# A change to a kernel

A Trainium2 kernel in raw Bass. Each change is traced through the code before it is run; then its result is given, and at the end why.

## The inputs

From the reference program:

~~~python
kernel_name = 'mk_xattn_ffn_d2_seqx_r4_0da4d4'
~~~

The reference program's inputs, by name, type and shape:

~~~text
x: float32 [16, 112, 256]
ctx_1024: float32 [16, 375, 256]
L0_xattn_Wqkv: float32 [256, 768]
L0_xattn_bqkv: float32 [768]
L0_xattn_Wqkv_aux: float32 [256, 768]
L0_xattn_bqkv_aux: float32 [768]
L0_xattn_Wo: float32 [256, 256]
L0_xattn_bo: float32 [256]
L0_xattn_g: float32 [16]
L0_ffn_W1: float32 [8, 256, 512]
L0_ffn_b1: float32 [8, 512]
L0_ffn_W2: float32 [8, 512, 256]
L0_ffn_b2: float32 [8, 256]
L0_ffn_Wr: float32 [256, 8]
L0_ffn_br: float32 [8]
L1_xattn_Wk: float32 [256, 256]
L1_xattn_Wv: float32 [256, 256]
L1_xattn_bv: float32 [256]
L1_xattn_Wq: float32 [256, 256]
L1_xattn_bq: float32 [256]
L1_xattn_Wo: float32 [256, 256]
L1_xattn_bo: float32 [256]
L1_ffn_Wg: float32 [256, 16]
L1_ffn_w1: float32 [16, 256, 1024]
L1_ffn_w2: float32 [16, 1024, 256]
~~~

## The kernel

This version passes the check below. Parts that the changes do not touch are left out, as marked.

~~~python
import math
from contextlib import ExitStack
import concourse.bass as bass
from concourse import mybir
F32 = mybir.dt.float32
BF16 = mybir.dt.bfloat16
I32 = mybir.dt.int32
ALU = mybir.AluOpType
ACT = mybir.ActivationFunctionType
AX = mybir.AxisListType.X
B, T, D = 16, 112, 256
S = 375
H, DH = 16, 16
KC, NC = 125, 3
CHUNKS = ((0, 128), (128, 128), (256, S - 256))
KV = S + T
# ... lines 17 to 19 left out
NT = len(TERMS_Q)
QK = NT * DH
ROWS = QK + 6
HG = 4
P = 128
E0, F0 = 8, 512
# ... lines 26 to 33 left out
K_WORDS = H * KV // 2
STACK = K_WORDS + H * T // 2
# ... lines 36 to 69 left out
    def real(self):
        return self.looped() or 0 <= self.c < self.n
# ... lines 72 to 88 left out
def program(nc, a, out):
    with ExitStack() as ctx:
# ... lines 91 to 94 left out
        def sem(name):
            handle = nc.alloc_semaphore(name=name)
            if g.phase_sems is not None:
                g.phase_sems.append(handle)
            return handle
# ... lines 100 to 102 left out
        def keep_busy(to, times):
            for _ in range(times):
                nc.tensor.matmul(to[:, 0:P], g.ident[:, :], g.ident[:, :], start=True, stop=True)
        g.sb, g.sem, g.dram, g.keep_busy = sb, sem, dram, keep_busy
        g.psum = ctx.enter_context(nc.psum_tensor("psum", [P, 8, 512], F32))
        g.bank = [g.psum[:, k, :] for k in range(8)]
        g.xs = sb("xs", [T, B, D])
# ... lines 110 to 123 left out
        g.s_w0 = sem("experts0_loaded")
        g.s_w2 = sem("experts0_down_loaded")
        g.s_qk = sem("qk_loaded")
        g.s_vo = sem("vo_loaded")
        g.s_biases = sem("biases_loaded")
        g.s_b1 = sem("b1_loaded")
        g.s_b2 = sem("b2_loaded")
        g.s_zero = sem("sorted_cleared")
# ... lines 132 to 134 left out
        g.s_made = [sem(f"made_loaded{p}") for p in range(2)]
        g.s_rows = [sem(f"rows_loaded{p}") for p in range(2)]
# ... lines 137 to 139 left out
        g.s_ring1 = [sem(f"w1_loaded{k}") for k in range(4)]
        g.s_ring2 = [sem(f"w2_loaded{k}") for k in range(4)]
# ... lines 142 to 155 left out
def ffn0_views(g):
# ... lines 157 to 168 left out
    g.b2 = part(E0 * D, "p (e d) -> p e d", e=E0)
def attention0(nc, a, g_):
    sem, dram, psum, bank, xs, ident, ident16 = g_.sem, g_.dram, g_.psum, g_.bank, g_.xs, g_.ident, g_.ident16
    neg_half, eps = g_.neg_half, g_.eps
    with ExitStack() as phase:
# ... lines 174 to 191 left out
        g_wide = early([P, H])
        inv_gate = early([P, 2, H])
        gate = early([P, 2, H])
# ... lines 195 to 202 left out
        k_parts = [early([P, 3, 2, KV], BF16) for p in range(2)]
        q_parts = [sb(f"q_parts{p}", [P, 3, 2, T], BF16) for p in range(2)]
        k_rest = early([P, 2, KV])
        q_rest = sb("q_rest", [P, 2, T])
        k_stack = [g_.stacks[0:ROWS, p, 0:K_WORDS].bitcast(BF16).rearrange("r (h n) -> r h n", h=H) for p in range(3)]
        q_stack = [g_.stacks[0:ROWS, p, K_WORDS:STACK].bitcast(BF16).rearrange("r (h n) -> r h n", h=H) for p in range(3)]
        k_flat = [k_stack[p].rearrange("r h n -> r (h n)") for p in range(3)]
        q_flat = [q_stack[p].rearrange("r h t -> r (h t)") for p in range(3)]
        v = [early([P, NC + 1, H, 2 * DH]) for p in range(2)]
        neg_max = sb("neg_max", [T, 2, H])
        max_rest = sb("max_rest", [T, 2, H])
        max_parts = sb("max_parts", [T, 2, 3, H], BF16)
        mt = sb("mt", [QK, T], BF16)
        probs = [sb(f"probs{k}", [P, 4, T]) for k in range(PROBS - 2)] + [early([P, 4, T]) for k in range(2)]
        pv = [sb(f"pv{u}", [P, 2, 2, T]) for u in range(2)]
        inv_sum = [sb(f"inv_sum{u}", [T, H]) for u in range(2)]
# ... lines 219 to 221 left out
        sides = normed[0:ROWS, :, :, :].rearrange("t g s d -> t (g s d)").bitcast(BF16)[:, 0:KV]
        bv = [probs[o][0:T, :, :].rearrange("t j q -> t (j q)")[:, 0:D] for o in range(2)]
        bv_mix, bv_t = mixed_rows[:, :, :].rearrange("t u d -> t (u d)"), mixed
        g_.b1_rows = early([E0 * (F0 // P), P])
        r = router0(nc, g_, phase, bank[4], lambda n: bank[3 if n.c >= LATE else 5][0:T, 0:E0])
        bias_rows = r.rows[0][0:3, 0:D]
        bias_turned = r.rows[1][0:3, 0:D].rearrange("r (a n) -> r a n", a=2)
        nexts_i = sb("nexts_i", [1, E0], I32)
        def slot(k, n):
            return w_p[0:1, k // 6, k // 2 % 3, k % 2, 0:n]
        sizes = dict(tile_no=TILES, edges=ROW_TILES, regions=E0, one_row=E0, taken=E0, tiles_of=E0, tiles_to=E0,
                     owner=TILES, start=TILES, local=TILES, inside=TILES, offset=TILES)
        table = {name: slot(k, n) for k, (name, n) in enumerate(sizes.items())}
        passed = k_rest[0:1, 0, 0:TILES * E0].rearrange("t (j e) -> t j e", e=E0)
        ends = k_rest[0:1, 1, 0:TILES * E0].rearrange("t (j e) -> t j e", e=E0)
        over = k_rest[0:1, 0, 2 * P:2 * P + E0 * ROW_TILES].rearrange("t (e r) -> t e r", e=E0)
        PAD = P + 2 * T
        def pad(engine, experts):
            engine.wait_ge(s["nexts_ready"], 1)
            empty = g_.empty[0:PAD // 4, :].rearrange("p (o n) -> p o n", o=1).broadcast_to((PAD // 4, 4, ROW0))
            for e in experts:
                at = engine.value_load(nexts_i[0:1, e:e + 1], min_val=0, max_val=E0 * REGION - PAD)
                places = g_.sorted0[bass.ds(at, PAD), :].rearrange("(o p) n -> p o n", o=4)
                engine.dma_start(places, empty).then_inc(s["padded"], 16)
        s = {n: sem(n) for n in """consts wk_loaded w_loaded wv_loaded w_made bias_made bias_mm bias_ready x0_loaded x1_loaded x2_loaded x3_loaded x5_loaded bias_loaded out_loaded o_loaded sides_made sides_ready
            g_limit g_exp gate_step inv_gate_ready bv_mix bv_mm bv_t c_mm c_ready
            ln_stats_ready ln_mv_ready ln_eps_ready ln_rstd_ready xn_ready xc_ready
            xt_mm ct_mm xt_ready ct_ready v01_mm v23_mm v_ready qk_mm ka0_mm ka1_mm
            high_done rest_done mid_done low_done scored max_done msplit mt_mm mt_ready
            logits_mm exp_done pv_done pv_out turned_mm inverted scaled mixed_made mixed_mm mixed_ready wo_mm x1_ready
            dve_turns pool_turns sp_turns
            table_made totals nexts_ready padded table_step b1_mm b1_made""".split()}
        s_spill = [sem(f"ct_spilled{p}") for p in range(2)]
        s_ctx = [sem(f"ctx_loaded{p}") for p in range(2)]
        s_stack = [sem(f"stack_ready{p}") for p in range(3)]
        s_mr = [sem(f"max_ready{p}") for p in range(2)]
        block = phase.enter_context(nc.Block(no_gpsimd_drain=True))
        def home(b):
            return 4 if b.c == 1 else 0
        def side(n):
            return 4 if n.c == 0 else 0
        def copy_queries(engine, b, part):
            for t in range(NT):
                if TERMS_Q[t] == part:
                    engine.dma_start(q_stack[b.third][t:QK:NT, :, :], q_parts[b.parity][:, part, :, :]).then_inc(s_stack[b.third], 16)
        @block.sync
        def _(sp):
            def load_context(n):
                rows = a["ctx_1024"][n.at()]
                whole = rows[:, 0:2 * P, :].rearrange("o (c k) d -> k (o c) d", k=P)
                sp.dma_start(ctx_in[n.parity][:, 0:2, :], whole).then_inc(s_ctx[n.parity], 16)
                sp.dma_start(ctx_in[n.parity][0:CHUNKS[2][1], 2, :], rows[:, 2 * P:S, :].rearrange("o k d -> k (o d)")).then_inc(s_ctx[n.parity], 16)
            sp.dma_start(xs[:, 0, :], a["x"][0]).then_inc(s["x0_loaded"], 16)
            load_context(Item(0, 0, B))
            sp.dma_start(bias_rows[0:2, :], a["L0_xattn_bqkv"][0:2 * D].rearrange("(r n) -> r n", r=2)).then_inc(s["bias_loaded"], 16)
            sp.dma_start(bias_rows[2:3, :], a["L0_xattn_bqkv_aux"][D:2 * D].rearrange("(r n) -> r n", r=1)).then_inc(s["bias_loaded"], 16)
            sp.dma_start(xs[:, 1, :], a["x"][1]).then_inc(s["x1_loaded"], 16)
            def load_rows(first, end, done):
                sp.dma_start(xs[:, first:end, :], a["x"][first:end].rearrange("b t d -> t b d")).then_inc(s[done], 16)
            def load_expert(e):
                to_1 = g_.w1[:, e.at(), :, :].rearrange("p o k f -> p (o k) f")
                sp.dma_start(to_1, a["L0_ffn_W1"][e.at()].rearrange("o (k p) f -> p (o k) f", p=P)).then_inc(g_.s_w0, 16)
            def copy_keys(b, part):
# ... lines 285 to 297 stand in the diff
                sp.dma_start(g_.ct_dram[b.at()].rearrange("o p a n -> p (o a) n"), ct[b.parity][:, :, :]).then_inc(s_spill[b.parity], 16)
            def step(b):
                if (b + 1).real() and b.c != 1:
                    if b.c >= 1:
                        sp.wait_ge(s["ct_mm"], b.count())
                        sp.sem_inc(s["sp_turns"], 1)
                    load_context(b + 1)
                if b.c == 0:
                    sp.dma_start(xs[:, 2, :], a["x"][2]).then_inc(s["x2_loaded"], 16)
                    load_sides()
                    sp.wait_ge(s["ct_mm"], 1)
                    sp.sem_inc(s["sp_turns"], 1)
                    load_context(b + 2)
                    spill(b)
                if b.c == 3:
                    load_rows(FEW, B, "x5_loaded")
                if b.real():
                    if (b - 3).real():
                        sp.wait_ge(s["logits_mm"], (b - 3).count(16, 16))
                    sp.wait_ge(s["high_done"], b.count(6, 5))
                    copy_queries(sp, b, 0)
                    sp.wait_ge(s["high_done"], b.count(6, 6))
                    copy_keys(b, 0)
                    sp.wait_ge(s["low_done"], b.count(2, 1))
                    copy_queries(sp, b, 1)
                    copy_queries(sp, b, 2)
                    sp.wait_ge(s["mid_done"], b.count(2, 2))
                    copy_keys(b, 1)
                    sp.wait_ge(s["low_done"], b.count(2, 2))
# ... lines 327 to 332 stand in the diff
                    load_expert(b - FIRST)
                if b.c == FIRST + E0:
                    sp.wait_ge(r.own["emptied"], 2)
                    sp.dma_start(g_.sorted0[E0 * REGION:E0 * REGION + P, :], g_.empty[:, :]).then_inc(g_.s_zero, 16)
            def load_down(first, end):
                for e in range(first, end):
                    sp.dma_start(g_.w2[:, e, :, :], a["L0_ffn_W2"][e].rearrange("(k p) d -> p k d", p=P)).then_inc(g_.s_w2, 16)
            def load_later(b):
                if b.c == B + 1:
                    sp.wait_ge(s["logits_mm"], 16 * (B - 2))
                    sp.wait_ge(s_mr[(B - 2) % 2], 16 * (1 + (B - 2) // 2))
                    load_down(0, E0 // 2)
                if b.c == 4:
                    for b_, n in ((g_.bq, "L1_xattn_bq"), (g_.bv, "L1_xattn_bv")):
                        for k in range(2):
                            sp.dma_start(b_[:, k:k + 1], a[n][k * P:(k + 1) * P].rearrange("(p o) -> p o", o=1)).then_inc(g_.s_biases, 16)
                    sp.dma_start(g_.row[:, :], a["L1_xattn_bo"].rearrange("(o n) -> o n", o=1).broadcast_to((T, D))).then_inc(g_.s_biases, 16)
                    sp.dma_start(g_.wg[:, :, :], a["L1_ffn_Wg"].rearrange("(k p) e -> p k e", p=P)).then_inc(g_.s_biases, 16)
                    sp.dma_start(g_.b1_rows, a["L0_ffn_b1"].rearrange("e (f p) -> (e f) p", p=P)).then_inc(g_.s_b1, 16)
                if b.c == B + 2:
                    pad(sp, range(0, 5))
                if b.c == B + 3:
                    sp.wait_ge(s["logits_mm"], 16 * B)
# ... lines 356 to 362 stand in the diff
            unrolled_steps(sp, whole_step)
            for p in range(2):
                sp.wait_ge(s_spill[p], 16 * B // 2)
            sp.wait_ge(g_.s_w0, 16 * E0)
            sp.wait_ge(g_.s_zero, 16)
        @block.gpsimd
        def _(pool):
            def ln(b):
                pool.wait_ge(s["ln_mv_ready"], b.count(1, 1))
                nc.gpsimd.tensor_tensor(ln_rstd[:, 0:1], ln_mv[:, 1:2], eps[0:T, :], ALU.add).then_inc(s["ln_eps_ready"], 1)
                pool.wait_ge(s["ln_eps_ready"], b.count(1, 1))
                nc.gpsimd.tensor_tensor(ln_rstd[:, 1:2], ln_rstd[:, 0:1], neg_half[0:T, :], ALU.pow).then_inc(s["ln_rstd_ready"], 1)
            pool.memset(neg_half[:, :], -0.5).then_inc(s["consts"], 1)
            pool.memset(eps[:, :], EPS).then_inc(s["consts"], 1)
            pool.memset(ident[:, :], 0.0).then_inc(s["consts"], 1)
            pool.memset(ident16[:, :], 0.0).then_inc(s["consts"], 1)
            pool.wait_ge(s["consts"], 4)
            for m in (ident, ident16):
                pool.affine_select(out=m[:, :], in_=m[:, :], compare_op=ALU.not_equal, fill=1.0, base=0,
                                   pattern=[[-1, P]], channel_multiplier=1).then_inc(s["consts"], 1)
            ln(Item(0, 0, B))
            pool.wait_ge(s["ln_rstd_ready"], 1)
            own, other = sides[QK:ROWS, S:KV], sides[QK:ROWS, 0:S]
            pool.memset(sides[QK:ROWS, :], 0.0).then_inc(s["sides_made"], 1)
            pool.wait_ge(s["sides_made"], 1)
            pool.affine_select(out=other, in_=other, compare_op=ALU.is_ge, fill=1.0, base=-3,
                               pattern=[[0, S]], channel_multiplier=1).then_inc(s["sides_made"], 1)
            pool.affine_select(out=own, in_=own, compare_op=ALU.is_ge, fill=1.0, base=2,
                               pattern=[[0, T]], channel_multiplier=-1).then_inc(s["sides_made"], 1)
            pool.wait_ge(s["sides_made"], 3)
            r.constants(pool)
            r.empty_rows(pool, g_.empty)
            def add_c(b):
                pool.wait_ge(s["xn_ready"], b.count(1, 1))
                row = xs[:, b.at(), :].rearrange("t o d -> t (o d)")
                nc.gpsimd.tensor_tensor(row, row, c_wide[:, :], ALU.add).then_inc(s["xc_ready"], 1)
            def step(b):
# ... lines 400 to 403 left out
                if (b - 2).real():
                    if not b.looped() and b.c == 2:
                        pool.wait_ge(s["c_ready"], 1)
# ... lines 407 to 430 left out
        def _(act):
            of_x, of_aux = (a[name].rearrange("(a p) n -> p a n", p=P) for name in ("L0_xattn_Wqkv", "L0_xattn_Wqkv_aux"))
            act.dma_start(w_aux[:, :, 0:D], of_aux[:, :, D:2 * D]).then_inc(s["wk_loaded"], 16)
            act.dma_start(w_x[:, :, 0:2 * D], of_x[:, :, 0:2 * D]).then_inc(s["w_loaded"], 16)
            act.wait_ge(s["consts"], 4)
            nc.scalar.copy(mt[:, 0:1], eps[0:QK, :])
            act.dma_start(w_aux[:, :, D:2 * D], of_aux[:, :, 2 * D:3 * D]).then_inc(s["wv_loaded"], 16)
            act.dma_start(w_x[:, :, 2 * D:3 * D], of_x[:, :, 2 * D:3 * D]).then_inc(s["wv_loaded"], 16)
            g_row = a["L0_xattn_g"].rearrange("(o h) -> o h", o=1)
            act.dma_start(g_wide[:, :], g_row.broadcast_to((P, H))).then_inc(s["out_loaded"], 16)
            for o, name in enumerate(("L0_xattn_bqkv", "L0_xattn_bqkv_aux")):
                row = a[name][2 * D:3 * D].rearrange("(o n) -> o n", o=1)
                act.dma_start(bv[o], row.broadcast_to((T, D))).then_inc(s["out_loaded"], 16)
            bo = a["L0_xattn_bo"].rearrange("(o n) -> o n", o=1)
            act.dma_start(wo[:, :, :], a["L0_xattn_Wo"].rearrange("(a p) n -> p a n", p=P)).then_inc(s["o_loaded"], 16)
            act.dma_start(c_wide[:, :], bo.broadcast_to((T, D))).then_inc(s["o_loaded"], 16)
# ... lines 447 to 451 left out
            def maxima_out(n):
# ... lines 453 to 455 left out
                nc.scalar.copy(mt[:, :], bank[side(n) + 3][0:QK, 256:256 + T // 2].bitcast(BF16)).then_inc(s["mt_ready"], 1)
                act.wait_ge(s["mt_ready"], n.count(1, 1))
                act.dma_start(q_stack[n.third][QK:ROWS, :, :], mt[:, :]).then_inc(s_mr[n.parity], 16)
# ... lines 459 to 461 left out
            def step(b):
# ... lines 463 to 497 left out
                if (b - 1).real():
                    n = b - 1
                    act.wait_ge(s["v01_mm"], n.count(1, 1))
                    nc.scalar.copy(v[n.parity][:, 0:2, :, 0:DH],
                                   bank[home(b)][:, :].rearrange("p (c h d) -> p c h d", c=2, h=H)).then_inc(s["v_ready"], 1)
                if (b - 4).real() and (b - 2).real():
                    r.copy_in(act, b - 4)
                if (b - 1).real():
                    act.wait_ge(s["v23_mm"], n.count(1, 1))
                    last_rows = CHUNKS[2][1]
                    nc.scalar.copy(v[n.parity][0:last_rows, 2, :, 0:DH],
                                   bank[home(b) + 1][0:last_rows, 0:D].rearrange("p (h d) -> p h d", h=H)).then_inc(s["v_ready"], 1)
                    nc.scalar.copy(v[n.parity][0:T, 3, :, 0:DH],
                                   bank[home(b) + 1][0:T, D:2 * D].rearrange("p (h d) -> p h d", h=H)).then_inc(s["v_ready"], 1)
# ... lines 512 to 514 left out
                if b.real():
                    if (b - 2).real():
                        act.wait_ge(s_stack[(b - 2).third], (b - 2).turn(192, 192, 3))
                    if not b.looped() and b.c == 0:
                        act.wait_ge(s["bias_ready"], 1)
# ... lines 520 to 522 left out
                    for h in range(2):
                        for o, high in enumerate((k_parts[b.parity][:, 0, h, S:KV], q_parts[b.parity][:, 0, h, :])):
# ... lines 525 to 532 left out
        def _(dve):
            def ln(b):
                if b.c in (0, 1, 2, 3, FEW):
                    dve.wait_ge(s[f"x{b.c}_loaded"], 16)
                row = xs[:, b.at(), :].rearrange("t o d -> t (o d)")
# ... lines 538 to 547 left out
            def heads_inside():
                for o, raw in ((2, w_aux[:, :, 0:D]), (0, w_x[:, :, 0:D]), (1, w_x[:, :, D:2 * D])):
                    if o == 2:
                        dve.wait_ge(s["wk_loaded"], 16)
                    if o == 0:
                        dve.wait_ge(s["bias_loaded"], 32)
                        nc.vector.tensor_copy(bias_turned[:, :, :].rearrange("r a (d h) -> r a d h", d=DH),
                                              bias_rows[:, :].rearrange("r (h a d) -> r a d h", a=2, d=DH)).then_inc(s["bias_made"], 1)
                        dve.wait_ge(s["w_loaded"], 16)
                    for c in range(2):
                        nc.vector.tensor_copy(w_p[:, c, o, :, :].rearrange("p a (d h) -> p a d h", d=DH),
                                              raw[:, c, :].rearrange("p (h a d) -> p a d h", a=2, d=DH)).then_inc(s["w_made"], 1)
                dve.wait_ge(s["bias_mm"], 1)
                nc.vector.tensor_copy(bias_t[:, :, :], bank[7][:, 0:6].rearrange("p (a o) -> p a o", a=2)).then_inc(s["bias_ready"], 1)
            heads_inside()
            def limit():
                dve.wait_ge(s["out_loaded"], 16 * 3)
                nc.vector.tensor_scalar(g_wide[:, :], g_wide[:, :], -80.0, 80.0, ALU.max, ALU.min).then_inc(s["g_limit"], 1)
            def gates():
                dve.wait_ge(s["g_exp"], 2)
                nc.vector.tensor_scalar(inv_gate[:, :, :], inv_gate[:, :, :], 1.0, None, ALU.add).then_inc(s["inv_gate_ready"], 1)
                dve.wait_ge(s["inv_gate_ready"], 1)
                nc.vector.reciprocal(gate[:, :, :], inv_gate[:, :, :]).then_inc(s["gate_step"], 1)
                dve.wait_ge(s["gate_step"], 1)
                for o in range(2):
                    row = bv[o].rearrange("t (h d) -> t h d", h=H)
                    wide = gate[0:T, o, :].rearrange("t (h o) -> t h o", o=1).broadcast_to((T, H, DH))
                    nc.vector.tensor_tensor(row, row, wide, ALU.mult).then_inc(s["gate_step"], 1)
                dve.wait_ge(s["gate_step"], 3)
                nc.vector.tensor_tensor(bv_mix[:, :], bv[0], bv[1], ALU.add).then_inc(s["bv_mix"], 1)
                for p in range(2):
                    for c in range(NC + 1):
# ... lines 580 to 585 stand in the diff
                dve.sem_inc(s["dve_turns"], 1)
                turned = bank[6 + u][0:T, :].rearrange("t (k d) -> t k d", k=H)
                nc.vector.reciprocal(inv_sum[u][:, :].rearrange("t (k o) -> t k o", o=1), turned[:, :, DH:DH + 1]).then_inc(s["inverted"], 1)
                dve.wait_ge(s["inverted"], n.count(2, u + 1))
                nc.vector.tensor_tensor(normed[:, :, :, :].rearrange("t g s (j d) -> t (g s j) d", d=DH), turned[:, :, 0:DH],
                                        inv_sum[u][:, :].rearrange("t (k o) -> t k o", o=1).broadcast_to((T, H, DH)), ALU.mult).then_inc(s["scaled"], 1)
                dve.wait_ge(s["scaled"], n.count(2, u + 1))
                nc.vector.tensor_tensor(mixed_rows[:, u, :].rearrange("t (g d) -> t g d", g=2), normed[:, :, 0, :], normed[:, :, 1, :],
                                        ALU.add).then_inc(s["mixed_made"], 1)
            def lay_out():
                step, vec = s["table_step"], nc.vector
                def wide(name, rows, to):
                    pattern = "t (o e) -> t o e" if rows else "t (j o) -> t j o"
                    return table[name].rearrange(pattern, o=1).broadcast_to(to)
                dve.wait_ge(s["totals"], 2)
                vec.tensor_copy(table["taken"], bank[7][0:1, 0:E0]).then_inc(step, 1)
                dve.wait_ge(step, 1)
                vec.tensor_tensor(over, wide("taken", False, (1, E0, ROW_TILES)), wide("edges", True, (1, E0, ROW_TILES)),
# ... lines 604 to 609 left out
                vec.tensor_tensor(passed, wide("tiles_to", True, (1, TILES, E0)), wide("tile_no", False, (1, TILES, E0)),
# ... lines 611 to 613 left out
                vec.tensor_tensor(ends, passed, wide("tiles_to", True, (1, TILES, E0)), ALU.mult).then_inc(step, 1)
# ... lines 615 to 632 left out
            def rest_qk(b):
                for h in range(2):
                    for o, (rest, high) in enumerate(((k_rest[:, h, S:KV], k_parts[b.parity][:, 0, h, S:KV]), (q_rest[:, h, :], q_parts[b.parity][:, 0, h, :]))):
# ... lines 636 to 638 left out
            def constant():
                dve.wait_ge(s["o_loaded"], 32)
                dve.wait_ge(s["c_mm"], 1)
                nc.vector.tensor_tensor(c_wide[:, :], bank[3][0:T, 0:D], c_wide[:, :], ALU.add).then_inc(s["c_ready"], 1)
            def step(b):
                for k in range(8):
                    if (b - 2).real():
# ... lines 646 to 653 left out
                        nc.vector.tensor_reduce(neg_max[:, 1, h:h + 2], psum[0:T, pair:pair + 2, S:KV], AX, ALU.max, negate=True).then_inc(s["max_done"], 1)
                    if (b - 4).real() and not (b - 2).real():
                        if k == 1 and b.c != B + 3:
                            r.stats(dve, b - 4, xs, s["x1_ready"])
                        if k == 5:
                            r.norm(dve, b - 4, xs)
                if (b - 2).real():
                    n = b - 2
                    dve.wait_ge(s["max_done"], n.count(8, 8))
                    if (n - 1).real():
                        dve.wait_ge(s["mt_mm"], n.count())
                    nc.vector.tensor_copy(max_parts[:, :, 0, :], neg_max[:, :, :]).then_inc(s["msplit"], 1)
                    dve.wait_ge(s["msplit"], n.count(4, 1))
                    nc.vector.tensor_tensor(max_rest[:, :, :], neg_max[:, :, :], max_parts[:, :, 0, :], ALU.subtract).then_inc(s["msplit"], 1)
                    dve.wait_ge(s["msplit"], n.count(4, 2))
                    nc.vector.tensor_copy(max_parts[:, :, 1, :], max_rest[:, :, :]).then_inc(s["msplit"], 1)
                    dve.wait_ge(s["msplit"], n.count(4, 3))
                    nc.vector.tensor_tensor(max_parts[:, :, 2, :], max_rest[:, :, :], max_parts[:, :, 1, :], ALU.subtract).then_inc(s["msplit"], 1)
                if (b - 4).real() and (b - 2).real():
# ... lines 673 to 680 stand in the diff
                if b.c == 1:
                    gates()
                if (b - 4).real():
                    r.choose(dve, b - 4, r.bias[:, :])
                if b.real():
                    if (b - 1).real():
                        dve.wait_ge(s["low_done"], b.count(2))
                    dve.wait_ge(s["high_done"], b.count(6, 1))
                    rest_k(b, 1)
                if (b - 4).real() and b.c != B + 2:
                    r.place_rows(dve, b - 4)
                    r.place_done(b - 4)
                if b.real():
                    dve.wait_ge(s["high_done"], b.count(6, 5))
                    rest_qk(b)
                    dve.wait_ge(s["high_done"], b.count(6, 6))
                    rest_k(b, 0)
# ... lines 698 to 707 left out
                if (b - 3).real():
# ... lines 709 to 711 left out
                    row = xs[:, n.at(), :].rearrange("t o d -> t (o d)")
                    nc.vector.tensor_tensor(row, bank[1][0:T, 0:D], row, ALU.add).then_inc(s["x1_ready"], 1)
                if b.c == B + 2:
                    r.stats(dve, b - 3, xs, s["x1_ready"])
# ... lines 716 to 727 left out
        def _(pe):
            pe.wait_ge(s["consts"], 6)
            g_.keep_busy(bank[6], 10)
            def turn_bias():
                pe.wait_ge(s["bias_made"], 1)
                for h in range(2):
                    last = nc.tensor.transpose(bank[7][:, 3 * h:3 * h + 3], bias_turned[:, h, :], ident[0:3, 0:3])
                last.then_inc(s["bias_mm"], 1)
# ... lines 736 to 740 left out
            def constant_row():
                pe.wait_ge(s["bv_t"], 1)
                pe.wait_ge(s["o_loaded"], 32)
# ... lines 744 to 756 left out
            def max_scores(n, k):
# ... lines 758 to 769 left out
                for j in range(2):
                    h = 2 * k + j
                    rows = min(P, (H - h) * T)
                    last = nc.tensor.matmul(bank[side(n) + 2 - 2 * (k % 2) + j][0:rows, 0:KV], q_flat[n.third][0:QK, h * T:h * T + rows],
                                            k_stack[n.third][0:QK, h, :], start=True, stop=True)
                last.then_inc(s["scored"], 1)
            def logits(n, k):
# ... lines 777 to 785 left out
                for j in range(4):
                    h = 4 * g + j
                    first = h * KV + lo
                    wide = min(P, H * KV - first)
                    last = nc.tensor.matmul(bank[4 + k % 2][0:wide, j * T:(j + 1) * T], k_flat[n.third][:, first:first + wide],
# ... lines 791 to 800 left out
                    col = (2 * (g % 2) + o) * T
                    last = nc.tensor.matmul(bank[6 + g // 2][32 * j:32 * j + 32, col:col + T], v[n.parity][0:keys, chunk, h, :],
                                            probs[k % PROBS][0:keys, j, :], start=(c <= 1), stop=(c == 0 or c == 3))
                last.then_inc(s["pv_done"], 1)
            def total(n):
                pe.wait_ge(r.s["placing"], n.count(3, 1))
                to = bank[7 if n.c == B - 1 else 2]
                nc.tensor.matmul(to[0:1, 0:E0], r.ones[:, 0:1], g_.acc[1 - n.parity][:, :], start=True, stop=True).then_inc(s["totals"], 1)
            def turn_context(b, h):
                for c, (lo, keys) in enumerate(CHUNKS):
                    last = nc.tensor.transpose(bank[home(b) + 1 + h][:, lo:lo + keys], ctx_in[b.parity][0:keys, c, h * P:(h + 1) * P],
                                               ident[0:keys, 0:keys])
                return last
            def keys_of(b, h):
                for a_ in range(2):
                    last = nc.tensor.matmul(bank[home(b) + (0, 3)[h]][:, 0:S], w_p[:, a_, 2, h, :], ct[b.parity][:, a_, :],
                                            start=(a_ == 0), stop=(a_ == 1))
# ... lines 818 to 824 stand in the diff
                logits(n, 1)
            def slots(b):
                n, ahead = b - 3, b - 2
                def keys(first, end):
                    if n.real():
                        for k in range(first, end):
                            logits(n, k)
                def maxima(first, end):
                    if ahead.real():
                        for k in range(first, end):
                            max_scores(ahead, k)
                def sums(first, end):
                    if n.real():
                        for k in range(first, end):
                            values(n, k)
                if n.c == B - 2:
                    first_logits(n)
                if n.c == 0:
# ... lines 843 to 885 left out
            def turn_maxima(n):
                pe.wait_ge(s["msplit"], n.count(4, 4))
                pe.wait_ge(s["max_done"], n.count(8, 8))
                nc.tensor.transpose(bank[side(n) + 3][0:QK, 256:256 + T // 2].bitcast(BF16), max_parts[:, :, :, :].rearrange("t s k h -> t (s k h)"),
                                    ident16[0:T, 0:T]).then_inc(s["mt_mm"], 1)
            def third_step(b):
# ... lines 892 to 902 left out
                values_of(v_n, 0)
                values_of(v_n, 1)
                max_scores(n, 2)
                pe.wait_ge(s["ct_ready"], b.count(2, 1))
                values_of(v_n, 2)
                max_scores(n, 3)
                values_of(v_n, 3)
                max_scores(n, 4)
                constant_row()
                max_scores(n, 5)
                pe.wait_ge(s["c_ready"], 1)
                keys_of(b, 1)
                max_scores(n, 6)
                pe.wait_ge(s["ct_ready"], b.count(2, 2))
                queries_of(b, 0)
                max_scores(n, 7)
                queries_of(b, 1)
# ... lines 920 to 925 stand in the diff
                    return
                slots(b)
                if b.real():
                    if (b - 2).real():
                        pe.wait_ge(s["max_done"], (b - 2).count(8, 7))
                    pe.wait_ge(s_ctx[b.parity], b.turn(32, 32))
                    turn_context(b, 1)
                if (b - 4).real() and not (b - 2).real():
                    r.turn(pe, b - 4, ident)
                if b.real():
                    pe.wait_ge(s["xn_ready"], b.count(1, 1))
                    if (b - 2).real():
                        pe.wait_ge(s["max_done"], (b - 2).count(8, 8))
                    turn_rows(b)
                    turn_context(b, 0).then_inc(s["ct_mm"], 1)
                    if b.c == 0:
                        turn_bias()
                if (b - 2).real():
                    turn_maxima(b - 2)
                if (b - 3).real():
                    turn(b - 3, 0)
                    turn(b - 3, 1)
# ... lines 948 to 954 stand in the diff
                        pe.wait_ge(s["wv_loaded"], 32)
                    if b.real():
                        pe.wait_ge(s["xt_ready"], b.count(1, 1))
                        pe.wait_ge(s["ct_ready"], b.count(2, 1))
                    else:
                        pe.wait_ge(s["max_done"], (b - 2).count(8, 8))
                    values_of(n, 0)
                    values_of(n, 1)
                    values_of(n, 2)
                    if (b - 4).real():
                        r.turn(pe, b - 4, ident)
                    values_of(n, 3)
                elif (b - 2).real():
                    r.turn(pe, b - 4, ident)
                if (b - 4).real():
                    r.score(pe, b - 4)
                if (b - 3).real():
                    turn_back(b - 3, 0)
                    if b.c > B:
                        g_.keep_busy(bank[2], 2)
# ... lines 975 to 977 left out
                    if b.c > B + 1:
                        g_.keep_busy(bank[2], 2)
                if b.real():
# ... lines 981 to 984 left out
                    if b.c == 0:
                        pe.wait_ge(s["w_made"], 2)
                    keys_of(b, 1)
                    if b.c == 0:
                        pe.wait_ge(s["w_made"], 6)
# ... lines 990 to 1007 left out
                if (b - 4).real() and not b.real():
                    if b.c == B + 3:
                        g_.keep_busy(bank[6], 4)
# ... lines 1011 to 1013 left out
                    if b.c == B:
                        g_.keep_busy(bank[2], 4)
                    if b.c == B + 1:
                        total(b - 4)
                    if b.c == B + 2:
                        pe.wait_ge(g_.s_b1, 16)
                        nc.tensor.transpose(bank[0][:, 0:E0 * (F0 // P)], g_.b1_rows[:, :], ident[0:E0 * (F0 // P), 0:E0 * (F0 // P)]).then_inc(s["b1_mm"], 1)
                        g_.keep_busy(bank[4], 8)
                    if b.c == B + 3:
                        total(b - 4)
                        g_.keep_busy(bank[4], 24)
            unrolled_steps(pe, step)
def batch_routing(nc, g, phase, experts, region, tag, scores, scored, counts, acc, expd=None, deep=2):
# ... lines 1027 to 1031 left out
    r.before = sb("before", [T, T], BF16)
# ... lines 1033 to 1045 left out
    s = {n: g.sem(f"{tag}_{n}") for n in "made steps chosen started counted placed placing over pool_turns".split()}
    scattered = [g.sem(f"{tag}_scattered{p}") for p in range(deep)]
# ... lines 1048 to 1128 left out
def router0(nc, g, phase, turn_bank, counts):
    def sb(name, shape, dt=F32):
        return g.sb(f"r0_{name}", shape, dt, phase)
    s = {n: g.sem(f"r0_{n}") for n in "loaded emptied stats mv eps rstd normed turned xt scored dve_turns".split()}
# ... lines 1133 to 1147 left out
    def stats(dve, n, xs, x_ready):
        dve.wait_ge(x_ready, n.count(1, 1))
        dve.sem_inc(s["dve_turns"], 1)
        nc.vector.bn_stats(r.stat[:, :], xs[:, n.at(), :].rearrange("t o d -> t (o d)")).then_inc(s["stats"], 1)
# ... lines 1152 to 1159 left out
    def norm(dve, n, xs):
        dve.wait_ge(s["rstd"], n.count(1, 1))
        if (n - 2).real():
            dve.wait_ge(r.scattered[n.parity], (n - 2).turn(16, 16))
            dve.wait_ge(s["turned"], (n - 2).count(1, 1))
        nc.vector.tensor_scalar(r.rows[n.parity][:, 0:D], xs[:, n.at(), :].rearrange("t o d -> t (o d)"), r.mv[:, 0:1], r.deviation[:, 1:2],
                                ALU.subtract, ALU.mult).then_inc(s["normed"], 1)
        nc.vector.tensor_copy(r.rows[n.parity][:, width - 1:width], r.number[:, n.at()])
# ... lines 1168 to 1184 left out
    r.empty_rows, r.stats, r.rstd, r.norm, r.turn, r.copy_in, r.score = empty_rows, stats, rstd, norm, turn, copy_in, score
    return r
def ffn0(nc, a, g):
    bank = g.bank
    K2 = F0 // P
    with ExitStack() as phase:
        b1, b2, w2, owner_i, offset_i = g.b1, g.b2, g.w2, g.owner_i, g.offset_i
        s = {n: g.sem("f0_" + n) for n in "x_mm x_copy w1_taken up hid down down_copy index_ready sp_turns pool_turns setup_mm setup_copy row_made".split()}
        s_in = [g.sem(f"f0_tile_loaded{k}") for k in range(4)]
        s_out = [g.sem(f"f0_tile_stored{p}") for p in range(2)]
        with ExitStack() as tiles:
# ... lines 1196 to 1204 left out
            spare = TILES % 2
            wo_t = hid[spare][:, :, :].rearrange("p f t -> p (f t)").rearrange("p (k d) -> p k d", k=2)
            bv_wide = xt2[spare][:, :, 0:T]
            def up_bank(j, f):
                return bank[4 * j.parity + f // 2]
            def tile_steps(engine, step):
                steps(engine, step, TILES, 6, TILES - 3, end, 4)
            block = nc.Block(no_gpsimd_drain=True)
            with block:
                @block.sync
                def _(sp):
                    def load(j):
                        at = sp.value_load(offset_i[0:1, j.at()], min_val=0, max_val=E0 * REGION)
                        if (j - 4).real():
                            sp.wait_ge(s["x_mm"], (j - 4).count(1, 1))
                            sp.wait_ge(s["index_ready"], (j - 4).count(1, 1))
                            sp.sem_inc(s["sp_turns"], 1)
# ... lines 1222 to 1227 stand in the diff
                        sp.dma_start(places, empty).then_inc(g.s_zero, 16)
                    def step(j):
                        if (j + 4).real():
                            load(j + 4)
                        if CLEAR_FROM <= j.c < CLEAR_FROM + E1 * C1 // P:
                            clear_places(j.c - CLEAR_FROM)
                        if j.c in (8, 10, 12, 14):
                            n = ("Wq", "Wk", "Wo", "Wv")[(j.c - 8) // 2]
                            loaded = g.s_qk if n in ("Wq", "Wk") else g.s_vo
                            sp.dma_start(g.weights[n], a["L1_xattn_" + n].rearrange("(k p) d -> p k d", p=P)).then_inc(loaded, 16)
                        if j.c % 2 == 1 and j.c < 16:
                            load_w(nc, sp, a, g, Item(0, j.c // 4, E1, 4), 1 + j.c // 2 % 2)
                    for c in range(end):
                        step(Item(0, c, TILES))
                    sp.wait_ge(g.s_zero, 16 * (1 + E1 * C1 // P))
                    sp.wait_ge(s_out[0], 16 * ((TILES + 1) // 2))
                    sp.wait_ge(s_out[1], 16 * (TILES // 2))
# ... lines 1245 to 1268 left out
                def _(act):
# ... lines 1270 to 1288 left out
                    def setup_copies():
                        act.wait_ge(s["down"], TILES - 1)
                        act.wait_ge(g.s_biases, 16 * 6)
                        nc.scalar.copy(bv_wide, g.bv[:, :].rearrange("p (k o) -> p k o", o=1).broadcast_to((P, 2, T))).then_inc(s["setup_copy"], 1)
# ... lines 1293 to 1303 left out
                def _(dve):
# ... lines 1305 to 1310 left out
                    def step(j):
                        if (j + 1).real():
                            take_weights(j + 1)
                        if not j.looped() and j.c == 1:
                            dve.wait_ge(g.s_b2, 16)
                        if (j - 1).real():
# ... lines 1317 to 1321 left out
                            nc.vector.tensor_tensor(y[n.parity][:, :], bank[6 + n.parity][:, 0:D],
                                                    b2[:, bass.ds(e, 1), :].rearrange("p o d -> p (o d)"), ALU.add).then_inc(s["down_copy"], 1)
# ... lines 1324 to 1327 left out
                def _(pe):
# ... lines 1329 to 1335 left out
                    g.keep_busy(bank[7], 6)
# ... lines 1337 to 1390 left out
                    g.keep_busy(bank[0], 8)
def attention1(nc, a, out, g):
    bank, xs, ident = g.bank, g.xs, g.ident
    with ExitStack() as phase:
# ... lines 1395 to 1398 left out
        def psem(name):
            return [g.sem(f"a1_{name}{p}") for p in range(2)]
# ... lines 1401 to 1414 left out
        s = {n: g.sem("a1_" + n) for n in """x2 stats2 mv2 eps2 rstd2 xn2 xc t2 xt2 q_mm q scored maxed
# ... lines 1416 to 1423 left out
        with block:
            @block.sync
            def _(sp):
# ... lines 1427 to 1436 left out
                def step(b):
# ... lines 1438 to 1450 left out
                    if (b - 3).real():
                        sp.wait_ge(s["x3"], (b - 3).count(1, 1))
                        sp.sem_inc(s["sp_turns"], 1)
                        sp.dma_start(out[(b - 3).at()].rearrange("o t d -> t (o d)"), xs[:, (b - 3).at(), :].rearrange("t o d -> t (o d)")).then_inc(s["x3_stored"], 16)
# ... lines 1455 to 1466 left out
            def _(pool):
                def ahead(b):
                    rstd_of(pool, b, 2, mv2, rstd2)
                    pool.wait_ge(s["xn2"], b.count(1, 1))
                    stream = xs[:, b.at(), :].rearrange("t o d -> t (o d)")
# ... lines 1472 to 1484 left out
            def _(act):
                def step(b):
# ... lines 1487 to 1530 left out
                    if (b - 3).real():
# ... lines 1532 to 1536 left out
                        nc.scalar.copy(rows[n.quarter][:, D:2 * D], xs[:, n.at(), :].rearrange("t o d -> t (o d)")).then_inc(s["rows"], 1)
                attention_steps(act, step)
            @block.vector
            def _(dve):
                def mean(b, k, stats, mv):
                    stream = xs[:, b.at(), :].rearrange("t o d -> t (o d)")
# ... lines 1543 to 1546 left out
                def norm(b, k, mv, rstd, xn, t_done, row_done=None):
                    stream = xs[:, b.at(), :].rearrange("t o d -> t (o d)")
                    dve.wait_ge(s[f"rstd{k}"], b.count(1, 1))
                    if (b - 2).real():
                        dve.wait_ge(t_done, (b - 2).count(1, 1))
                        if row_done is not None:
                            dve.wait_ge(row_done, (b - 2).count(1, 1))
                    nc.vector.tensor_scalar(xn[b.parity][:, :], stream, mv[:, 0:1], rstd[:, 1:2], ALU.subtract, ALU.mult).then_inc(s[f"xn{k}"], 1)
                def add_made(b):
                    stream = xs[:, b.at(), :].rearrange("t o d -> t (o d)")
# ... lines 1557 to 1562 left out
                norm(Item(0, 0, B), 2, mv2, rstd2, xn2, s["t2"])
                def step(b):
# ... lines 1565 to 1575 left out
                    if (b + 1).real():
                        norm(b + 1, 2, mv2, rstd2, xn2, s["t2"])
                    if (b - 2).real():
# ... lines 1579 to 1582 left out
                        stream = xs[:, n.at(), :].rearrange("t o d -> t (o d)")
# ... lines 1584 to 1600 left out
                    if (b - 2).real():
                        norm(b - 2, 3, mv3, rstd3, xn3, s["t3"], s["rows"])
                attention_steps(dve, step)
            @block.tensor
            def _(pe):
                def step(b):
                    if not b.looped() and b.c in (1, 2):
                        g.keep_busy(bank[7], 3)
# ... lines 1609 to 1646 left out
                    if (b - 3).real():
                        n = b - 3
                        if n.c == B - 1:
                            g.keep_busy(bank[0], 7)
# ... lines 1651 to 1672 left out
                    if (b - 4).real():
                        if b.real():
                            pe.wait_ge(s["q"], b.count(2, 2))
                        elif b.c == B + 3:
                            g.keep_busy(bank[0], 3)
# ... lines 1678 to 1688 left out
                g.keep_busy(bank[0], 10)
                attention_steps(pe, step)
                g.keep_busy(bank[0], 22)
# ... lines 1692 to 1699 left out
def ffn1(nc, a, out, g):
    bank = g.bank
    KF = F1 // P
    out_rows = out.rearrange("b t d -> (b t) d")
    s = {n: g.sem("f1_" + n) for n in "x_mm x_copy up hid_a hid_v down down_copy index_ready sp_turns pool_turns".split()}
    s_in = g.s_rows
    s_out = [g.sem(f"f1_rows_stored{p}") for p in range(2)]
    with ExitStack() as experts:
# ... lines 1708 to 1713 left out
        with block:
# ... lines 1715 to 1794 left out
            def _(pe):
# ... lines 1796 to 1802 left out
                g.keep_busy(bank[0], 2)
# ... lines 1804 to 1844 left out
~~~

## The check

Each version is built for the chip and then run in the instruction-level simulator with its race detector on. The run must end, and the outputs must be finite and agree with the reference within bounds. A version can fail by a data race, a semaphore race, a deadlock, NaN or inf, wrong values, a read of memory that it has not written, or a refusal by the build. The simulator fills memory that was never written with NaN and refuses most reads of bytes that still belong to an earlier tile.

## Change 1, to the kernel above

~~~diff
--- before.py
+++ after.py
@@ -285,13 +285,14 @@
                 for t in range(NT):
                     if TERMS_K[t] == part:
                         sp.dma_start(k_stack[b.third][t:QK:NT, :, :], k_parts[b.parity][:, part, :, :]).then_inc(s_stack[b.third], 16)
+            def load_side(p):
+                wide = sides[QK:ROWS, :].rearrange("k (o n) -> k o n", o=1).broadcast_to((ROWS - QK, H, KV))
+                sp.dma_start(k_stack[p][QK:ROWS, :, :], wide).then_inc(s["sides_ready"], 16)
             def load_sides():
                 sp.dma_start(r.w[:, :, :], a["L0_ffn_Wr"].rearrange("(k p) e -> p k e", p=P)).then_inc(r.own["loaded"], 16)
                 sp.dma_start(r.bias[:, :], a["L0_ffn_br"].rearrange("(o e) -> o e", o=1).broadcast_to((T, E0))).then_inc(r.own["loaded"], 16)
                 sp.wait_ge(s["sides_made"], 3)
-                for p in range(3):
-                    wide = sides[QK:ROWS, :].rearrange("k (o n) -> k o n", o=1).broadcast_to((ROWS - QK, H, KV))
-                    sp.dma_start(k_stack[p][QK:ROWS, :, :], wide).then_inc(s["sides_ready"], 16)
+                load_side(0)
             def spill(b):
                 sp.wait_ge(s["ct_ready"], b.count(2, 2))
                 sp.sem_inc(s["sp_turns"], 1)
@@ -327,6 +328,9 @@
                     copy_keys(b, 2)
                     if b.c > 0:
                         spill(b)
+                    if b.c == 1:
+                        load_side(1)
+                        load_side(2)
                 if b.c == 0:
                     load_rows(3, FEW, "x3_loaded")
                 if FIRST <= b.c < FIRST + E0:
@@ -356,7 +360,6 @@
                     pad(sp, range(5, E0))
                     sp.wait_ge(s_mr[(B - 1) % 2], 16 * (1 + (B - 1) // 2))
                     load_down(E0 // 2, E0)
-                    sp.dma_start(g_.b2, a["L0_ffn_b2"].rearrange("(o e) d -> o e d", o=1).broadcast_to((P, E0, D))).then_inc(g_.s_b2, 16)
             def whole_step(b):
                 step(b)
                 load_later(b)
@@ -580,6 +583,8 @@
                         o = 0 if c == NC else 1
                         nc.vector.tensor_copy(v[p][:, c, :, DH:2 * DH], inv_gate[:, o, :].rearrange("k (h o) -> k h o", o=1).broadcast_to((P, H, DH))).then_inc(s["inv_gate_ready"], 1)
             def normalise(n, u):
+                if n.c == 0 and u == 0:
+                    dve.wait_ge(s["sides_ready"], 48)
                 dve.wait_ge(s["turned_mm"], n.count(2, u + 1))
                 if (n - 1).real():
                     dve.wait_ge(s["mixed_mm"], n.count(2))
@@ -673,8 +678,10 @@
                     r.stats(dve, b - 4, xs, s["x1_ready"])
                 if (b - 3).real():
                     normalise(b - 3, 0)
+                    if b.c == B + 1:
+                        r.norm(dve, b - 4, xs)
                     normalise(b - 3, 1)
-                if (b - 4).real() and (b - 2).real():
+                if (b - 4).real() and (b - 2).real() and b.c != B + 1:
                     r.norm(dve, b - 4, xs)
                 if (b + 1).real() and b.c != 2:
                     ln(b + 1)
@@ -818,7 +825,8 @@
                 last.then_inc(s[f"ka{h}_mm"], 1)
             def first_logits(n):
                 if n.c == 0:
-                    pe.wait_ge(s["c_ready"], 1)
+                    pe.wait_ge(s["sides_ready"], 16)
+                if n.c == 1:
                     pe.wait_ge(s["sides_ready"], 48)
                 pe.wait_ge(s_mr[n.parity], n.turn(16, 16))
                 logits(n, 0)
@@ -920,6 +928,7 @@
                 pe.wait_ge(s["v_ready"], v_n.count(3, 1))
                 keys_of(b, 0)
                 turn_maxima(n)
+                g_.keep_busy(bank[6], 5)
             def step(b):
                 if b.c == 2:
                     third_step(b)
@@ -948,7 +957,7 @@
                     if b.c == B + 2:
                         pe.wait_ge(s["nexts_ready"], 1)
                     if b.c > B:
-                        g_.keep_busy(bank[2], 2)
+                        g_.keep_busy(bank[2], 7 if b.c == B + 1 else 2)
                 if (b - 1).real():
                     n = b - 1
                     if n.c == 0:
@@ -1222,6 +1231,7 @@
                         sp.dma_start(x_in[j.quarter][:, :], g.sorted0[bass.ds(at, P), :]).then_inc(s_in[j.quarter], 16)
                     for c in range(4):
                         load(Item(0, c, TILES))
+                    sp.dma_start(b2, a["L0_ffn_b2"].rearrange("(o e) d -> o e d", o=1).broadcast_to((P, E0, D))).then_inc(g.s_b2, 16)
                     def clear_places(part):
                         places = g.sorted1[part * P:(part + 1) * P, :].rearrange("p (h n) -> p h n", h=2)
                         empty = g.empty[:, :].rearrange("p (o n) -> p o n", o=1).broadcast_to((P, 2, ROW0))
~~~

### Trace

1. Inventory of the diff, hunk by hunk.
 - `load_side(p)` is split out of `load_sides`. The `b.c == 0` step issues only `load_side(0)`; it touches `sides`, `k_stack[p][QK:ROWS]` and `sides_ready`.
 - SP `step`, `b.c == 1`: `load_side(1)` and `load_side(2)` after `spill(b)`.
 - `load_later`, `B + 3`: the `g_.b2` DMA leaves.
 - DVE `normalise`: new wait `sides_ready >= 48` for `n.c == 0`, `u == 0`.
 - DVE `step`: at `b.c == B + 1`, `r.norm` moves between the two `normalise` calls.
 - PE `first_logits`: for `n.c == 0` the `c_ready` wait goes and `sides_ready` becomes 16; for `n.c == 1` it is 48.
 - PE `third_step`: five `keep_busy` matmuls into bank 6.
 - PE `step`: `keep_busy(bank[2], ...)` becomes 7 at `B + 1`.
 - `ffn0` SP: the `b2` DMA after four `load` calls, with `g.s_b2`.

2. Increments of `sides_ready`. Each `load_side(p)` ends in `.then_inc(s["sides_ready"], 16)`, so the total is still 3 x 16 = 48. SP issues p=0 inside `load_sides` in step 0 and p=1, p=2 at the end of step 1. Each DMA covers `ROWS - QK` = 6 partitions (`ROWS = QK + 6`).

3. Question: can the new `pe.wait_ge(s["sides_ready"], 16)` be met by something other than load 0? That needs SP's order between load 0's completion and the issue of loads 1 and 2. Between them SP waits on `ct_mm` 1, `ct_ready`, `high_done`, `low_done` and `mid_done`. None of these is raised by a side load. No printed SP line waits on `sides_ready`, so load 0's completion is not ordered before loads 1 and 2 are issued.

4. Could another engine supply that order indirectly? The printed waits on `sides_ready` are the two in `first_logits` and the one in `normalise`. `max_scores` for batch 0 reads `q_flat[n.third][0:QK, ...]` and `k_stack[n.third][0:QK, h, :]`, without the six side rows, so it has no need of load 0. The work that frees SP in step 1 is PE, ACT, DVE and Pool work on batches 0 and 1, and the printed parts of it read no side rows. Waits on left-out lines cannot be checked.

5. Timing against PE's wait. `slots(b)` uses `n = b - 3`, so batch 0's logits belong to PE step 3 or just before it; the exact call is left out. SP reaches the end of its step 1 on `low_done` and `ct_ready` for batch 1, which PE's step 1 already feeds. Nothing in those waits needs batch 0's logits, so loads 1 and 2 may already be issued when PE waits for 16.

6. By hand: all three loads are in flight and `sides_ready` is 0. The Trainium skill's DMA page says an HWDGE copy uses k engines, where k divides the slowest dims, and that the sequencer posts the other 16 - k at once. With 6 partitions outermost on both sides, k is 6, so each load gives 10 immediately. Loads 0 and 1 together give 20, which passes 16 with no side row landed. Even if k were 16, partial counts such as 8 + 8 would pass. The same page warns of exactly two DMAs in flight on one semaphore, and says completion is not FIFO per issuing engine.

7. Consequence: `logits(0, 0)` reads `k_flat[0]` side rows that this wait does not order after their DMA write. The wait value 16 can be met by different increments. The old code waited for the full 48, which no partial set can meet. The kernel also gives `x0_loaded`, `x1_loaded`, `x2_loaded` and `wk_loaded`, `w_loaded` their own names where a part is awaited. This is a semaphore race.

8. The waits for 48 (`n.c == 1`, `normalise`) equal the total, so they are sound. `normalise` writes `normed`, which `sides` aliases; its 48 holds that write until all three reads of `sides` end. SP's step 1 does not depend on DVE's step 3, so no cycle forms there.

9. The lost `c_ready` wait: `third_step` still has `pe.wait_ge(s["c_ready"], 1)` before `keys_of(b, 1)`, on the same in-order PE queue ahead of step 3. That covers bank 3's release.

10. `keep_busy(bank[6], 5)` at `b.c == 2`. `side(0)` is 4, so `max_scores` with even k writes banks 6 and 7, and odd k writes 4 and 5. The DVE reductions must have left bank 6. `turn_maxima(n)` just before waits `max_done` at `n.count(8, 8)`, which covers all eight, and its own transpose goes to bank 7. `ident` is already in use. The later `values` on bank 6 are PE work, in order after these.

11. `keep_busy(bank[2], 7)` only repeats the existing write at the same place; two matmuls were already legal there behind the same waits, and five more extend their time. Who next reads or writes bank 2 between engines is partly left out, though no ACT or DVE access to it is printed near that point.

12. `r.norm` at `b.c == B + 1`: n is B - 3. It waits on `rstd`, fed by `r.stats` just above, on `scattered` and on `turned` of n - 2. PE issues `turn(b - 3, 0)` and `turn(b - 3, 1)` before its `r.turn`, so `normalise(b - 3, 1)` can still get its `turned_mm`. The later call is excluded by `b.c != B + 1`, so `normed` counts once.

13. `b2`: the local name is bound by `b1, b2, w2, ... = g.b1, g.b2, g.w2`. The shape is unchanged, and DVE still waits `g.s_b2` at 16 at `j.c == 1`, before the first `b2` read. It is a single DMA on that semaphore, so 16 means all landed.

14. Weighing. The one surviving fault is `sides_ready >= 16` with three unordered 16-increment DMAs on it. It holds by structure, whatever times the simulator gives. Wrong values are unlikely, since loads normally finish long before step 3. The forecast is that the race detector reports a semaphore race at PE's wait.

Verdict before the run: it fails with a semaphore race (chance of passing: 9 in 100).

### Result

The version failed with a semaphore race.

~~~text
SemaphoreRace: PE (I-4324) waits for semaphore $159 sides_ready >= 16, which can be met by SP (I-64) (incremented it to 16) and also by SP (I-111) (incremented it to 48): on hardware the wait may pass after either.
~~~

## Trying a fix

Steps 3 and 7 found this. PE (I-4324) is the `sides_ready >= 16` wait; SP (I-64) matches `load_side(0)`, and SP (I-111), reaching 48, the last side load. SP must wait for 16 before issuing `load_side(1)`; this orders both later loads and needs no new semaphore.

~~~diff
--- before.py
+++ after.py
@@ -330,4 +330,5 @@
                         spill(b)
                     if b.c == 1:
+                        sp.wait_ge(s["sides_ready"], 16)
                         load_side(1)
                         load_side(2)
~~~

Before loads 1 and 2 are issued, nothing but load 0 can raise `sides_ready`, so their increments follow the ones both waits for 16 count. The total stays 48. The new SP wait needs only load 0, issued earlier on SP after `sides_made`, so it closes no cycle. What remains is a fault the first one hid, perhaps in the moved `r.norm`, the moved `b2` load or the calls of `first_logits` on left-out lines. Chance of passing: 87 in 100.

The patched version passed the check.

The run confirms that the SP wait removes the reported race and that no other fault stops the check; the patched version was not run on a chip. The patch cures the fault: both loads still leave in step 1. It gives up their overlap with load 0, and SP would stall there if load 0 were late. No hunk was tested alone, so the moved `r.norm` and `b2` load are passed only together.

## Why change 1 failed

A wait for a count is safe from an increment that it did not count if that increment is ordered after the wait or after the increments that it counted; loads 1 and 2 had neither order. This is the rule in the message. Before the change PE waited for 48, the total.

The Trainium skill's DMA page gives the chip's reason: with k = 6 each issued load posts 10 at once.

The trace in hindsight. The forecast was right. Steps 3 and 6 decided it: no printed SP wait on load 0, and 10 + 10 = 20 passes 16. The result settles the doubt of step 4 as far as the last load goes: no left-out wait ordered load 0 before it. Step 5 leaned on the left-out call of `first_logits`, and step 11 on left-out users of bank 2; the patched version keeps the keep-busy, `r.norm` and `b2` changes and passes, so the check objects to none of them together.

To carry over. When a wait on a semaphore shared by several DMAs is lowered from the full total to a partial count, check that each later DMA is issued only after the earlier one has completed, or only after the lowered wait has passed; otherwise add such an order or give the part its own semaphore.
